# A change to a kernel

A Trainium2 kernel in raw Bass. Each change is traced through the code before it is run; then its result is given, and at the end why.

## The inputs

From the reference program:

~~~python
kernel_name = 'mk_early_fusion_embed_d1_tok_img768_r4_820302'
~~~

The reference program's inputs, by name, type and shape:

~~~text
x: float32 [32, 3, 96, 96]
x_txt: int32 [32, 32]
L0_tok_proj_w: float32 [192, 768]
L0_tok_proj_b: float32 [192]
L0_tok_pos_emb: float32 [36, 192]
L0_txt_weight: float32 [8000, 192]
L0_attn_w_q: float32 [192, 768]
L0_attn_w_k: float32 [192, 768]
L0_attn_w_v: float32 [192, 768]
L0_attn_w_o: float32 [768, 192]
L0_attn_b_o: float32 [192]
L0_ffn_Wg: float32 [192, 4]
L0_ffn_bg: float32 [4]
L0_ffn_We: float32 [4, 192, 8]
L0_ffn_be: float32 [4, 8]
L0_ffn_W1: float32 [4, 8, 192, 768]
L0_ffn_b1: float32 [4, 8, 768]
L0_ffn_W2: float32 [4, 8, 768, 192]
L0_ffn_b2: float32 [4, 8, 192]
~~~

## The kernel

This version passes the check below. Parts that the changes do not touch are left out, as marked.

~~~python
import concourse.bass as bass
from concourse import mybir
from contextlib import ExitStack
F32, F16, I32 = mybir.dt.float32, mybir.dt.float16, mybir.dt.int32
ALU, ACT, AX = mybir.AluOpType, mybir.ActivationFunctionType, mybir.AxisListType
P = 128
B, S_IMG, S_TXT = 32, 36, 32
S = S_IMG + S_TXT
N = B * S
NT = N // P
D = 192
DR = D - P
# ... lines 13 to 18 left out
G, E, KG, KE = 4, 8, 2, 4
GE = G * E
M = 768
KM = M // P
# ... lines 23 to 27 left out
XROW = D + GE
SLOTS = 18
GRAN = 2 * P
# ... lines 31 to 33 left out
def build(nc, io):
    ctx = ExitStack()
    with ctx:
        def sb(name, shape, dt=F32):
            return ctx.enter_context(nc.sbuf_tensor(name, shape, dt))
        def dram(name, shape, dt=F32):
            return nc.dram_tensor(name, shape, dt).ap()
        d = dict(h0=dram("h0_d", [N, D]), attn=dram("attn_d", [N, D]),
                 xrow=dram("xrow_d", [NPADDED, XROW]), b1s=dram("b1s_d", [2, GE, M], F16),
                 y=[dram("ya_d", [NPADDED, D]), dram("yb_d", [NPADDED, D])])
        ident = sb("ident", [P, P])
        ident16 = sb("ident16", [P, P], F16)
# ... lines 46 to 55 stand in the diff
    with ctx:
        def sb(name, shape, dt=F32):
            return ctx.enter_context(nc.sbuf_tensor(name, shape, dt))
        def sem(name):
            return ctx.enter_context(nc.semaphore(name))
        bank = [ctx.enter_context(nc.psum_tensor(f"fbank{i}", [P, 512], F32)) for i in range(8)]
        tbank = [bank[2 + i][:, :].bitcast(F16) for i in range(2)]
        xp = sb("xp", [P, KF, S_IMG * B])
        pw = sb("pw", [P, KF, D])
        pos = sb("pos", [P, IMG_TILES, D])
        pbias = sb("pbias", [P, D])
        emb = sb("emb", [P, IMG_TILES, D])
        ids = sb("ids", [P, TXT_TILES], I32)
        idf = sb("idf", [P, TXT_TILES])
        idc = sb("idc", [P, TXT_TILES], I32)
# ... lines 71 to 111 left out
        s_wh, s_wl = sem("wqkv_high"), sem("wqkv_low")
# ... lines 113 to 121 left out
        s_turn = sem("pool_turn")
# ... lines 123 to 127 left out
        def _(sp):
            sp.dma_start(ids[:, :], io["idsT"][:, :]).then_inc(s_idin, 16)
            sp.dma_start(pw[:, :, :], io["pwT"][:, :, :]).then_inc(s_pw, 16)
            for t in range(IMG_TILES):
                sp.dma_start(xp[:, :, P * t:P * t + P], io["xpT"][:, :, P * t:P * t + P]).then_inc(s_patch[t], 16)
                if t == 1:
                    sp.dma_start(pbias[:, :], io["L0_tok_proj_b"].partition_broadcast(P)).then_inc(s_pos, 16)
                    for a in range(SG):
                        src = io["L0_tok_pos_emb"].rearrange("(t a) d -> a t d", a=SG)[a]
                        sp.dma_start(pos[B * a:B * a + B, :, :], src.partition_broadcast(B)).then_inc(s_pos, 16)
            sp.dma_start(ident[:, :], io["ident"][:, :]).then_inc(s_id, 16)
            sp.dma_start(ident16[:, :], io["ident16"][:, :]).then_inc(s_id, 16)
            sp.dma_start(wqkv[:, :], io["wqkv"][0:P, :]).then_inc(s_w, 16)
            for k in range(2):
                sp.dma_start(wqkvr[DR * k:DR * k + DR, :], io["wqkv"][P:D, :]).then_inc(s_w, 16)
            sp.dma_start(wo[:, :, :], io["L0_attn_w_o"].rearrange("(c p) d -> p c d", p=P)).then_inc(s_w, 16)
            sp.dma_start(bo[:, :], io["L0_attn_b_o"].partition_broadcast(P)).then_inc(s_w, 16)
# ... lines 145 to 154 left out
            sp.sem_inc(s_aout, 16)
            with sp.Fori(0, NPAIR) as i:
                for b in range(2):
                    sp.wait_ge(s_wev, 2 * i + b + 2)
                    sp.dma_start(attn_d[bass.ds(i * S2 + b * S, S), :], ao[:, b, :]).then_inc(s_aout, 16)
            sp.wait_ge(s_aout, 16 * B + 16)
        @block.gpsimd
        def _(pool):
            pool.wait_ge(s_idc, 1)
            for t in range(TXT_TILES):
                pool.indirect_dma_start(words[:, t, :], None, io["L0_txt_weight"][:, :],
                                        bass.IndirectOffsetOnAxis(ap=idc[:, t:t + 1], axis=0)).then_inc(s_words, 16)
            pool.wait_ge(s_tev, len(TG))
            pool.wait_ge(s_pad, 3)
            def columns(dst, k, done):
                nc.gpsimd.tensor_copy(dst[:, :, :], xnT[:, :, bass.ds(k * S2, S2)]).then_inc(done, 1)
# ... lines 171 to 174 left out
            with pool.Fori(0, NPAIR - 1) as i:
                pool.wait_ge(s_pf, 8 * i + 8)
                pool.sem_inc(s_turn, 1)
                columns(xv, i + 1, s_xv)
                pool.wait_ge(s_pf, 8 * i + 12)
                pool.sem_inc(s_turn, 1)
# ... lines 181 to 183 left out
        def _(pe):
            pe.wait_ge(s_pw, 16)
            for t in range(IMG_TILES):
# ... lines 187 to 189 left out
                for k in range(KF):
                    mm = nc.tensor.matmul(bank[t % 2][:, 0:D], xp[:, k, P * t:P * t + P], pw[:, k, :],
# ... lines 192 to 194 left out
            for g, (t0, n) in enumerate(TG):
# ... lines 196 to 198 left out
                for j in range(n):
                    for c in range(3):
                        o = P * (3 * j + c)
                        tr = nc.tensor.transpose(tbank[g % 2][:, o:o + P], x16[:, t0 + j, P * c:P * c + P],
                                                 ident16[:, :])
                tr.then_inc(s_tp, 1)
            pe.wait_ge(s_w, 80)
            pe.wait_ge(s_wl, 3)
            pe.wait_ge(s_pad, 3)
            TERMS = ((wh, 0), (wh, 1), (wl, 0), (whr, 2), (wlr, 2))
            def project_qk(k):
                pe.wait_ge(s_xq, k + 1)
                for f in range(4):
                    if not (isinstance(k, int) and 8 * k + f < 2):
                        pe.wait_ge(s_pev, 8 * k + f - 1)
                    for j in range(3):
                        c = 3 * f + j
                        for n, (w, x) in enumerate(TERMS):
                            mm = nc.tensor.matmul(bank[6 + f % 2][:, S2 * j:S2 * j + S2], w[:, P * c:P * c + P],
                                                  xq[:, x, :], start=(n == 0), stop=(n == len(TERMS) - 1))
                    mm.then_inc(s_pf, 1)
            def project_v(k):
                pe.wait_ge(s_xv, k + 1)
                for f in range(4):
                    b, half = divmod(f, 2)
# ... lines 224 to 267 left out
            def attend(k, first=False):
                transpose_probs(k)
                for b in range(2):
                    if not first:
# ... lines 272 to 279 left out
            attend(0, first=True)
            prepare(1)
            with pe.Fori(1, NPAIR - 1) as i:
# ... lines 283 to 288 left out
        def _(act):
# ... lines 290 to 295 left out
            for g, (t0, n) in enumerate(TG):
                act.wait_ge(s_xn, t0 + n)
                nc.scalar.copy(x16[:, t0:t0 + n, 0:P], xn[:, t0:t0 + n, 0:P])
                nc.scalar.copy(x16[:, t0:t0 + n, 2 * P:2 * P + DR], xn[:, t0:t0 + n, P:D]).then_inc(s_xh, 1)
            def copy_qk(k):
                for f in range(4):
                    act.wait_ge(s_pf, 8 * k + f + 1)
                    nc.scalar.mul(qk[:, 3 * f:3 * f + 3, :], bank[6 + f % 2][:, 0:3 * S2], 1 / WSCALE).then_inc(s_pev, 1)
            def copy_v(k, f):
                b, half = divmod(f, 2)
                act.wait_ge(s_pf, 8 * k + 4 + f + 1)
                w = INNER // 2
                nc.scalar.mul(v[:, b, w * half:w * half + w], bank[6 + f % 2][0:S, 0:w], 1 / WSCALE).then_inc(s_pev, 1)
            def exponentials(k, b):
                act.wait_ge(s_df, 2 * k + b + 1)
                nc.scalar.activation(ex[:, b], diff[:, b], ACT.Exp, scale=float(DH) ** -0.5).then_inc(s_ex, 1)
            def copy_output(k, b):
                act.wait_ge(s_wf, 2 * k + b + 1)
                act.wait_ge(s_aout, 32 * k + 16)
                nc.scalar.mul(ao[:, b, :], bank[5][0:S, 0:D], 1 / WSCALE).then_inc(s_wev, 1)
            def attend(k, first=False):
                for b in range(2):
                    act.wait_ge(s_ptf, 2 * k + b + 1)
                    for odd in range(2):
                        cp = nc.scalar.copy(probT[:, b, odd], bank[2 * b + odd][0:S, 0:HEADS_COLS])
                    cp.then_inc(s_ptev, 1)
                for b in range(2):
                    if not first:
                        copy_output(k - 1, b)
                    act.wait_ge(s_hf, 2 * k + b + 1)
                    nc.scalar.copy(hTh[:, b], bank[4][:, 0:HEADS_COLS]).then_inc(s_hh, 1)
# ... lines 327 to 332 left out
            act.sem_inc(s_wev, 1)
            copy_qk(0)
            prepare(0)
            attend(0, first=True)
            prepare(1)
            with act.Fori(1, NPAIR - 1) as i:
# ... lines 339 to 344 left out
        def _(dve):
            n = [0]
            def link(ins):
                n[0] += 1
                ins.then_inc(s_chain, 1)
                dve.wait_ge(s_chain, n[0])
            nc.vector.memset(eps[:, :], LN_EPS).then_inc(s_pad, 1)
            nc.vector.memset(xnT[:, :, N:N + S2], 0.0).then_inc(s_pad, 1)
            nc.vector.memset(wlr[DR:P, :], 0.0).then_inc(s_pad, 1)
            dve.wait_ge(s_idin, 16)
            link(nc.vector.tensor_copy(idf[:, :], ids[:, :]))
            nc.vector.tensor_scalar(idc[:, :], idf[:, :], 0.0, float(VOCAB - 1), ALU.max, ALU.min).then_inc(s_idc, 1)
            link(nc.vector.tensor_scalar(inside[:, :], idf[:, :], 0.0, None, ALU.is_ge))
            link(nc.vector.scalar_tensor_tensor(out=inside[:, :], in0=idf[:, :], scalar=float(VOCAB - 1),
                                                in1=inside[:, :], op0=ALU.is_le, op1=ALU.mult))
            dve.wait_ge(s_pos, 16 * (1 + SG))
            link(nc.vector.tensor_tensor(pos[:, :, :], pos[:, :, :],
                                         pbias[:, :].unsqueeze(1).broadcast_to([P, IMG_TILES, D]), ALU.add))
            for t in range(IMG_TILES):
                dve.wait_ge(s_pe, t + 1)
                nc.vector.tensor_tensor(emb[:, t, :], bank[t % 2][:, 0:D], pos[:, t, :], ALU.add).then_inc(s_emb, 1)
# ... lines 366 to 370 left out
            for n_, (low, high, raw, rows) in enumerate(((wl, wh, wqkv, P), (wlr, whr, wqkvr, DR), (wol, woh, wo, P))):
                dve.wait_ge(s_wh, n_ + 1)
                nc.vector.scalar_tensor_tensor(out=low[0:rows], in0=raw[0:rows], scalar=WSCALE,
                                               in1=high[0:rows], op0=ALU.mult, op1=ALU.subtract).then_inc(s_wl, 1)
# ... lines 375 to 382 left out
            for g, (t0, cnt) in enumerate(TG):
                dve.wait_ge(s_xh, g + 1)
                ts = slice(t0, t0 + cnt)
                nc.vector.tensor_tensor(x16[:, ts, P:2 * P], xn[:, ts, 0:P], x16[:, ts, 0:P], ALU.subtract)
                nc.vector.tensor_tensor(x16[:, ts, 2 * P + DR:2 * D], xn[:, ts, P:D], x16[:, ts, 2 * P:2 * P + DR],
                                        ALU.subtract).then_inc(s_x16, 1)
# ... lines 389 to 392 left out
            nc.vector.tensor_tensor(h0[:], h0[:], bo[:, :].unsqueeze(1).broadcast_to([P, NT, D]), ALU.add)
            def softmax(k):
                for b in range(2):
                    dve.wait_ge(s_sf, 2 * k + b + 1)
                    for odd in range(2):
                        sc = bank[2 * b + odd][0:S, 0:HEADS_COLS].rearrange("q (h k) -> q h k", k=S)
# ... lines 399 to 401 left out
                    for odd in range(2):
                        sc = bank[2 * b + odd][0:S, 0:HEADS_COLS].rearrange("q (h k) -> q h k", k=S)
                        sub = nc.vector.tensor_tensor(diff[:, b, odd], sc,
                                                      mx[:, b, odd, :].unsqueeze(2).broadcast_to([S, HP, S]),
                                                      ALU.subtract)
                    sub.then_inc(s_df, 1)
                for b in range(2):
                    dve.wait_ge(s_ex, 2 * k + b + 1)
                    nc.vector.tensor_reduce(den[:, b], ex[:, b], AX.X, ALU.add).then_inc(s_ach, 1)
# ... lines 411 to 416 left out
            def low_heads(k):
                for b in range(2):
                    dve.wait_ge(s_hh, 2 * k + b + 1)
                    nc.vector.tensor_tensor(hTl[:, b], bank[4][:, 0:HEADS_COLS].rearrange("q (h k) -> q h k", k=S),
                                            hTh[:, b], ALU.subtract).then_inc(s_hev, 1)
            dve.sem_inc(s_hev, 1)
            softmax(0)
            with dve.Fori(0, NPAIR - 1) as i:
                low_heads(i)
                softmax(i + 1)
            low_heads(NPAIR - 1)
def layer_norm(nc, dve, link, h, stats, mv, rstd, xn, s_var, s_std, s_xn):
    for t in range(NT):
        last = nc.vector.bn_stats(stats[:, t, :], h[:, t, :])
    link(last)
    for t in range(NT):
        last = nc.vector.bn_aggr(mv[:, t, :], stats[:, t, :])
    last.then_inc(s_var, 1)
    dve.wait_ge(s_std, 1)
    link(nc.vector.reciprocal(rstd[:, :], rstd[:, :]))
# ... lines 437 to 443 stand in the diff
            return ctx.enter_context(nc.sbuf_tensor(name, shape, dt))
        def sem(name):
            return ctx.enter_context(nc.semaphore(name))
        bank = [ctx.enter_context(nc.psum_tensor(f"rbank{i}", [P, 512], F32)) for i in range(8)]
        NR = G + GE
        TE = NT * GE
        at = sb("at", [P, NT, D])
        wr = sb("wr", [P, NR])
        wrr = sb("wrr", [DR, NR])
        br = sb("br", [P, NR])
# ... lines 454 to 465 left out
        xTr = sb("x2Tr", [DR, NT, P])
# ... lines 467 to 477 left out
        before = sb("before", [P, NT + 1, GE], F16)
# ... lines 479 to 481 left out
        pos_i = sb("pos_i", [P, GE, NT], I32)
        place_i = sb("place_i", [P, GE, NT], I32)
# ... lines 484 to 488 left out
        rhs = sb("rhs", [P, GE, NT, SLOTS], F16)
# ... lines 490 to 492 left out
        rhs_e = sb("rhs_e", [P, 2, NT, SLOTS], F16)
        codes = sb("codes", [P, GE * SLOTS])
        pos_code = sb("pos_code", [P, GE * SLOTS])
        pad_row = sb("pad_row", [P, 1])
        empty = sb("empty", [P, GE * SLOTS])
        tot = sb("tot", [1, GE])
        tot_i = sb("tot_i", [1, GE], I32)
# ... lines 500 to 521 left out
        def _(sp):
            for k, (t0, t1) in enumerate(AG):
                sp.dma_start(at[:, t0:t1, :], d["attn"].rearrange("(p t) d -> p t d", t=NT)[:, t0:t1, :]).then_inc(s_att[k], 16)
            sp.dma_start(b1[:, :], io["b1"][:, :]).then_inc(s_b1in, 16)
            for dst, src in ((wr, io["wr"][0:P, :]), (wrr, io["wr"][P:D, :]), (br, io["br"].partition_broadcast(P)),
                             (b2, io["b2"][:, :]), (ltri, io["ltri"][:, :]), (ones, io["ones"][:, :]),
                             (iota, io["iota"]), (code, io["code"][:, :]), (pad_row, io["pad_row"][:, :]),
                             (earlier, io["earlier"][:, :])):
# ... lines 530 to 546 left out
        def _(act):
# ... lines 548 to 551 left out
            nc.scalar.copy(x16[:, :, 2 * P:2 * P + DR], xn[:, :, P:D]).then_inc(s_hi, 1)
            for n, (x, ex) in enumerate(((gl, exp_g), (el, exp_e))):
# ... lines 554 to 556 left out
            with act.Fori(0, GE // 2) as e_pair:
                e = e_pair * 2
                for par in range(2):
                    if par == 0:
                        act.wait_ge(s_lf, e + 1)
                    nc.scalar.copy(place_e[:, par, :], place[:, bass.ds(e + par, 1), :]).then_inc(s_stage, 1)
                    nc.scalar.copy(rhs_e[:, par], rhs[:, bass.ds(e + par, 1)]).then_inc(s_stage, 1)
        @block.tensor
        def _(pe):
            for g, (t0, n) in enumerate(TG):
                pe.wait_ge(s_xn, t0 + n)
                for part, (rows, lo) in enumerate(((P, 0), (DR, P))):
                    if g >= 1:
                        pe.wait_ge(s_tev, 2 * g - 1 + part)
                    for j in range(n):
                        tr = nc.tensor.transpose(bank[part][0:rows, P * j:P * j + P],
                                                 xn[:, t0 + j, lo:lo + rows], ident[:, :])
# ... lines 574 to 576 left out
            for k, (t0, n) in enumerate(LG):
                for t in range(t0, t0 + n):
                    o = NR * (t - t0)
                    nc.tensor.matmul(bank[2 + k][:, o:o + NR], xT[:, t, :], wr[:, :], start=True, stop=False)
                    mm = nc.tensor.matmul(bank[2 + k][:, o:o + NR], xTr[:, t, :], wrr[:, :], start=False, stop=True)
                mm.then_inc(s_lg, 1)
            pe.wait_ge(s_bef, 1)
            for k, (t0, n) in enumerate(LG):
                for t in range(t0, t0 + n):
                    o = GE * (t - t0)
                    nc.tensor.matmul(bank[4 + k][:, o:o + GE], ltri[:, :], mask[:, t].rearrange("p g e -> p (g e)"),
                                     start=True, stop=False)
                    nc.tensor.matmul(bank[4 + k][:, o:o + GE], ones[:, :], before[:, t, :], start=False, stop=True)
            nc.tensor.matmul(bank[6][:, 0:GE], ones[:, :], before[:, NT, :], start=True, stop=True).then_inc(s_pos, 1)
            for g, (t0, n) in enumerate(TG):
                if g >= 1:
                    pe.wait_ge(s_ctev, g)
                for j in range(n):
                    tr = nc.tensor.transpose(bank[7][0:GE, P * j:P * j + P],
                                             comb[:, t0 + j].rearrange("p g e -> p (g e)"), ident[:, :])
                tr.then_inc(s_ct, 1)
            pe.wait_ge(s_ctev, len(TG))
            for t in range(NT):
                if t >= 2:
                    pe.wait_ge(s_b2ev, t - 1)
                nc.tensor.matmul(bank[t % 2][:, 0:D], combT[:, t, :], b2[:, :], start=True, stop=True).then_inc(s_b2f, 1)
            pe.sem_inc(s_lf, 1)
            with pe.Fori(0, GE // 2) as e_pair:
                e = e_pair * 2
                for par in range(2):
                    pe.wait_ge(s_oh, e + par + 1)
                    for t in range(NT):
                        mm = nc.tensor.matmul(bank[2 + par][:, 0:SLOTS], one_hot[:, par, :, t], rhs_e[:, par, t, :],
# ... lines 610 to 612 left out
        def _(dve):
            n = [0]
            def link(ins):
                n[0] += 1
                ins.then_inc(s_chain, 1)
                dve.wait_ge(s_chain, n[0])
# ... lines 619 to 621 left out
            nc.vector.scalar_tensor_tensor(out=b1l[:, :], in0=b1[:, :], scalar=WSCALE, in1=b1h[:, :],
                                           op0=ALU.mult, op1=ALU.subtract).then_inc(s_b1, 1)
            for k, (t0, t1) in enumerate(AG):
                dve.wait_ge(s_att[k], 16)
                last = nc.vector.tensor_tensor(h[:, t0:t1], h[:, t0:t1], at[:, t0:t1], ALU.add)
            link(last)
            layer_norm(nc, dve, link, h, stats, mv, rstd, xn, s_var, s_std, s_xn)
            for g, (t0, cnt) in enumerate(TG):
                for part, (rows, dst) in enumerate(((P, xT), (DR, xTr))):
                    dve.wait_ge(s_tp, 2 * g + part + 1)
                    nc.vector.tensor_copy(dst[0:rows, t0:t0 + cnt, :],
                                          bank[part][0:rows, 0:P * cnt].rearrange("q (t p) -> q t p", p=P)).then_inc(s_tev, 1)
            dve.wait_ge(s_hi, 1)
            nc.vector.tensor_tensor(x16[:, :, P:2 * P], xn[:, :, 0:P], x16[:, :, 0:P], ALU.subtract)
            nc.vector.tensor_tensor(x16[:, :, 2 * P + DR:2 * D], xn[:, :, P:D], x16[:, :, 2 * P:2 * P + DR],
                                    ALU.subtract)
            dve.wait_ge(s_in, 160)
            for k, (t0, cnt) in enumerate(LG):
                dve.wait_ge(s_lg, k + 1)
                lg = bank[2 + k][:, 0:NR * cnt].rearrange("p (t r) -> p t r", r=NR)
                nc.vector.tensor_tensor(gl[:, t0:t0 + cnt, 0, :], lg[:, :, 0:G],
                                        br[:, 0:G].unsqueeze(1).broadcast_to([P, cnt, G]), ALU.add)
                last = nc.vector.tensor_tensor(el[:, t0:t0 + cnt].rearrange("p t g e -> p t (g e)"), lg[:, :, G:NR],
                                               br[:, G:NR].unsqueeze(1).broadcast_to([P, cnt, GE]), ALU.add)
            link(last)
            def shift_and_rank(x, cmp, rank, top, width):
# ... lines 648 to 650 left out
                for j in range(width):
                    for lo, hi, op in ((0, j, ALU.is_gt), (j + 1, width, ALU.is_ge)):
                        if lo < hi:
                            last = nc.vector.tensor_tensor(
                                cmp[:, :, :, lo:hi, j], x[:, :, :, j:j + 1].broadcast_to(shape[:3] + [hi - lo]),
                                x[:, :, :, lo:hi], op)
                link(last)
                link(nc.vector.tensor_reduce(rank[:], cmp[:], AX.X, ALU.add))
                nc.vector.tensor_tensor(x[:], x[:], top[:].unsqueeze(3).broadcast_to(shape), ALU.subtract).then_inc(s_dif, 1)
            def gates(ex, rank, total, k):
                shape = list(ex.shape)
                link(nc.vector.tensor_scalar(rank[:], rank[:], float(k), None, ALU.is_lt))
                link(nc.vector.tensor_tensor(ex[:], ex[:], rank[:], ALU.mult))
                link(nc.vector.tensor_reduce(total[:], ex[:], AX.X, ALU.add))
                link(nc.vector.reciprocal(total[:], total[:]))
                link(nc.vector.tensor_tensor(ex[:], ex[:], total[:].unsqueeze(3).broadcast_to(shape), ALU.mult))
# ... lines 667 to 679 left out
            for t in range(NT):
                last = nc.vector.tensor_tensor(before[:, t + 1, :], before[:, t, :],
                                               mask[:, t].rearrange("p g e -> p (g e)"), ALU.add)
                if t < NT - 1:
                    link(last)
            last.then_inc(s_bef, 1)
            nc.vector.tensor_copy(mask_f[:], mask[:].rearrange("p t g e -> p (g e) t"))
            nc.vector.tensor_copy(code_b[:], code[:, :].unsqueeze(1).broadcast_to([P, GE, NT]))
            nc.vector.memset(rhs[:, :, :, NT:SLOTS], 0.0)
            dve.wait_ge(s_pos, 1)
            for k, (t0, cnt) in enumerate(LG):
                last = nc.vector.tensor_copy(pos_i[:, :, t0:t0 + cnt],
                                             bank[4 + k][:, 0:GE * cnt].rearrange("p (t e) -> p e t", e=GE))
            link(last)
            nc.vector.tensor_scalar(place_i[:], pos_i[:], P - 1, None, ALU.bitwise_and)
            link(nc.vector.tensor_scalar(pos_i[:], pos_i[:], P.bit_length() - 1, None, ALU.arith_shift_right))
            link(nc.vector.tensor_copy(tile_of[:], pos_i[:]))
            link(nc.vector.scalar_tensor_tensor(out=place[:], in0=place_i[:], scalar=1.0, in1=mask_f[:],
                                                op0=ALU.add, op1=ALU.mult))
            link(nc.vector.tensor_scalar(place[:], place[:], -1.0, None, ALU.add))
            for a in range(NT):
                last = nc.vector.scalar_tensor_tensor(out=rhs[:, :, :, a], in0=tile_of[:], scalar=float(a),
                                                      in1=code_b[:], op0=ALU.is_equal, op1=ALU.mult)
            last.then_inc(s_rhs, 1)
            link(nc.vector.tensor_scalar(tot[:, :], bank[6][0:1, 0:GE], float(GRAN - 1), None, ALU.add))
            link(nc.vector.tensor_copy(tot_i[:, :], tot[:, :]))
# ... lines 706 to 711 stand in the diff
                                         n_f[:, :].unsqueeze(1).broadcast_to(e2), ALU.mult))
            link(nc.vector.tensor_reduce(g0_f[:, :], prod[:, :].rearrange("o (a b) -> o a b", b=GE), AX.X, ALU.add))
            link(nc.vector.tensor_copy(gran0[:, :], g0_f[:, :]))
            for g, (t0, cnt) in enumerate(TG):
                dve.wait_ge(s_ct, g + 1)
                nc.vector.tensor_copy(combT[:, t0:t0 + cnt, :],
                                      bank[7][0:GE, 0:P * cnt].rearrange("q (t p) -> q t p", p=P)).then_inc(s_ctev, 1)
            for t in range(NT):
                dve.wait_ge(s_b2f, t + 1)
                nc.vector.tensor_tensor(h[:, t, :], h[:, t, :], bank[t % 2][:, 0:D], ALU.add).then_inc(s_b2ev, 1)
            with dve.Fori(0, GE // 2) as e_pair:
                e = e_pair * 2
                for par in range(2):
                    dve.wait_ge(s_stage, 2 * e + 2 * par + 2)
                    nc.vector.tensor_tensor(one_hot[:, par], place_e[:, par, :].unsqueeze(1).broadcast_to([P, P, NT]),
                                            iota[:, :, :], ALU.is_equal).then_inc(s_oh, 1)
                for par in range(2):
                    dve.wait_ge(s_lf, e + par + 2)
                    nc.vector.tensor_copy(codes[:, bass.ds((e + par) * SLOTS, SLOTS)],
                                          bank[2 + par][:, 0:SLOTS]).then_inc(s_lev, 1)
            dve.wait_ge(s_lev, GE)
            nc.vector.tensor_scalar(pos_code[:, :], codes[:, :], 0.0, None, ALU.is_gt)
            link(nc.vector.tensor_scalar(empty[:, :], codes[:, :], 0.0, pad_row[:, 0:1], ALU.is_equal, ALU.mult))
# ... lines 735 to 741 stand in the diff
            return ctx.enter_context(nc.sbuf_tensor(name, shape, dt))
        def sem(name):
            return ctx.enter_context(nc.semaphore(name))
        raw1 = sb("raw1", [P, M])
        raw1r = sb("raw1r", [P, M])
        raw2 = sb("raw2", [P, KM * D])
        w1h = [sb(f"w1h{i}", [P, M], F16) for i in range(2)]
        w1l = [sb(f"w1l{i}", [P, M], F16) for i in range(2)]
        w1hr = [sb(f"w1hr{i}", [P, M], F16) for i in range(2)]
        w1lb = [sb(f"w1lb{i}", [P, M], F16) for i in range(2)]
        w2h = [sb(f"w2h{i}", [P, KM * D], F16) for i in range(2)]
        w2l = [sb(f"w2l{i}", [P, KM * D], F16) for i in range(2)]
        BROW = (DR, DR + 32)
        KB = BROW[1] + 1
        xrow = [sb(f"xg{i}", [P, XROW]) for i in range(2)]
        xT = sb("xT", [P, 2, 3, P], F16)
        xTb = sb("xTb", [P, 2, P], F16)
        hid = [sb(f"hid{i}", [P, KM * P]) for i in range(2)]
        hidh = [sb(f"hidh{i}", [P, KM * P], F16) for i in range(2)]
        hidl = [sb(f"hidl{i}", [P, KM * P], F16) for i in range(2)]
        weight = sb("weight", [P, 2])
        part = [sb(f"part{i}", [P, D]) for i in range(2)]
# ... lines 764 to 769 stand in the diff
        ops = [ctx.enter_context(nc.psum_tensor(f"ops{i}", [P, 512], F32)) for i in range(2)]
# ... lines 771 to 781 stand in the diff
        s_y, s_fin, s_out = sem("sums_in"), sem("result_ready"), sem("result_stored")
# ... lines 783 to 797 stand in the diff
            def load(par, e, n):
                sp.dma_start(raw1[:, :], W1[bass.ds(e * D, P), :]).then_inc(s_raw, 16)
                for k in range(2):
                    sp.dma_start(raw1r[DR * k:DR * k + DR, :], W1[bass.ds(e * D + P, DR), :]).then_inc(s_raw, 16)
                sp.dma_start(raw2[:, :], W2[bass.ds(e, 1), :, :].rearrange("o p n -> (o p) n")).then_inc(s_raw, 16)
            def load_bias(par, e):
                for k in range(2):
                    sp.dma_start(w1lb[par][BROW[k]:BROW[k] + 1, :], d["b1s"][k, bass.ds(e, 1), :]).then_inc(s_bias[par], 16)
            load(0, 0, 0)
            sp.wait_ge(s_w3, 2)
            load_bias(0, 0)
            with sp.Fori(0, GE // 2) as e_pair:
                e0 = e_pair * 2
                for par in range(2):
                    after = (e0 + par + 1) % GE
                    sp.wait_ge(s_wl, e0 + par + 1)
                    load(1 - par, after, e0 + par + 1)
                    first = sp.value_load(gran0[0:1, bass.ds(e0 + par, 1)], min_val=0, max_val=MAXG)
                    sp.wait_ge(s_l2[1], first + 1)
                    load_bias(1 - par, after)
            total = sp.value_load(gran0[0:1, GE:GE + 1], min_val=GE, max_val=MAXG)
            for i in range(2):
                sp.wait_ge(s_put[i], total * 16 + 32 + 16 * i)
                sp.dma_start(ysum[i][:, :, :], d["y"][i][0:N, :].rearrange("(p t) d -> p t d", t=NT)).then_inc(s_y, 16)
            for par in range(2):
                sp.wait_ge(s_bias[par], GE * 16 + 32 * (1 - par))
            sp.wait_ge(s_fin, 1)
            sp.dma_start(io["out"].rearrange("(p t) d -> p t d", t=NT), ysum[0][:, :, :]).then_inc(s_out, 16)
            sp.wait_ge(s_out, 16)
        @block.gpsimd
        def _(pool):
            for at in (get_at, kept_at, *put_at):
                nc.gpsimd.iota(at[:, :], [[0, at.shape[1]]], base=N, channel_multiplier=1).then_inc(s_set, 1)
            pool.wait_ge(s_set, 6)
            def stand():
                pool.sem_inc(s_pool_turn, 1)
            def get():
                for i in range(2):
                    pool.indirect_dma_start(xrow[i][:, :], None, d["xrow"][:, :],
                                            bass.IndirectOffsetOnAxis(ap=get_at[:, i:i + 1], axis=0)).then_inc(s_get, 16)
            def put(i):
                pool.indirect_dma_start(d["y"][i][:, :], bass.IndirectOffsetOnAxis(ap=put_at[i][:, :], axis=0),
# ... lines 840 to 867 stand in the diff
            total = pool.value_load(gran0[0:1, GE:GE + 1], min_val=GE, max_val=MAXG)
            turn(total, None)
# ... lines 870 to 880 stand in the diff
            def transpose_x(n):
                pe.wait_ge(s_get, n * 32)
                for i in range(2):
                    for c in range(3):
                        tr = nc.tensor.transpose(xps[:, (3 * i + c) * P:(3 * i + c + 1) * P],
                                                 xrow[i][:, DR * c:DR * c + DR].bitcast(F16), ident16[:, :])
                tr.then_inc(s_xf, 1)
            def layer1(par, i):
                for bank_, c0, cn in PARTS:
                    for c in range(c0, c0 + cn):
                        o = hps[i][bank_][:, P * (c - c0):P * (c - c0) + P]
                        col = slice(P * c, P * c + P)
                        terms = ((w1h[par][:, col], xT[:, i, 0, :]), (w1h[par][:, col], xT[:, i, 1, :]),
                                 (w1l[par][:, col], xT[:, i, 0, :]), (w1hr[par][:, col], xT[:, i, 2, :]),
                                 (w1lb[par][0:KB, col], xTb[0:KB, i, :]))
                        for k, (w, x) in enumerate(terms):
                            mm = nc.tensor.matmul(o, w, x, start=(k == 0), stop=(k == len(terms) - 1))
                    mm.then_inc(s_l1, 1)
            def layer2(par, i, g):
                for n, (bank_, c0, cn) in enumerate(PARTS):
                    pe.wait_ge(s_hl, g * 4 + (2 * i + n + 1))
                    for c in range(c0, c0 + cn):
                        col, wcol = slice(P * c, P * c + P), slice(D * c, D * c + D)
                        for a, w in ((hidh, w2h), (hidh, w2l), (hidl, w2h)):
                            mm = nc.tensor.matmul(ops[i][:, 0:D], a[i][:, col], w[par][:, wcol],
# ... lines 906 to 929 stand in the diff
                act.wait_ge(s_raw, n * 64)
                if first is not None:
                    act.wait_ge(s_l2[1], first + 1)
# ... lines 933 to 939 stand in the diff
                        act.wait_ge(s_l1, g * 4 + (2 * i + n + 1))
                        cols = slice(P * c0, P * (c0 + cn))
# ... lines 942 to 959 stand in the diff
                nc.vector.tensor_copy(xT[:], px)
                nc.vector.tensor_copy(xTb[0:DR, :, :], px[0:DR, :, 2, :]).then_inc(s_xt, 1)
                for i in range(2):
                    last = nc.vector.tensor_copy(wall[:, i, :], xrow[i][:, D:XROW])
                last.then_inc(s_used, 1)
            def evacuate(i, g):
                dve.wait_ge(s_l2[i], g + 2)
# ... lines 967 to 975 stand in the diff
                        dve.wait_ge(s_h, g * 4 + (2 * i + n + 1))
                        cols = slice(P * c0, P * (c0 + cn))
                        nc.vector.tensor_tensor(hidl[i][:, cols], hid[i][:, cols], hidh[i][:, cols],
                                                ALU.subtract).then_inc(s_hl, 1)
# ... lines 980 to 986 stand in the diff
                nc.vector.memset(w1lb[i][DR:P, :], 0.0).then_inc(s_w3, 1)
            nc.vector.memset(xTb[DR:P, :, :], 0.0).then_inc(s_w3, 1)
            dve.wait_ge(s_w3, 3)
            for r in BROW:
                nc.vector.memset(xTb[r:r + 1, :, :], 1.0).then_inc(s_xtb, 1)
# ... lines 992 to 1000 stand in the diff
            nc.vector.tensor_tensor(ysum[0][:], ysum[0][:], ysum[1][:], ALU.add).then_inc(s_fin, 1)
def kernel(x, x_txt, L0_tok_proj_w, L0_tok_proj_b, L0_tok_pos_emb, L0_txt_weight, L0_attn_w_q, L0_attn_w_k,
           L0_attn_w_v, L0_attn_w_o, L0_attn_b_o, L0_ffn_Wg, L0_ffn_bg, L0_ffn_We, L0_ffn_be, L0_ffn_W1,
           L0_ffn_b1, L0_ffn_W2, L0_ffn_b2):
    import numpy as np
    import concourse.bacc as bacc
    from concourse.bass_utils import run_bass_kernel_spmd
    a = np.asarray
    side = 16
    edge = 96 // side
    patches = a(x).reshape(B, 3, edge, side, edge, side).transpose(3, 5, 1, 2, 4, 0).reshape(KF, P, S_IMG * B)
    token = np.arange(N).reshape(P, NT) - HALF_N
    arrays = {
# ... lines 1014 to 1024 left out
        "ident": np.eye(P, dtype=np.float32), "ident16": np.eye(P, dtype=np.float16),
# ... lines 1026 to 1032 left out
    io, inputs = {}, {}
    for name, value in arrays.items():
        value = np.ascontiguousarray(value)
        inputs[f"in_{name}"] = value
        io[name] = nc.dram_tensor(f"in_{name}", value.shape, mybir.dt.from_np(value.dtype), kind="ExternalInput").ap()
    io["out"] = nc.dram_tensor("out", [N, D], F32, kind="ExternalOutput").ap()
    build(nc, io)
    r = run_bass_kernel_spmd(nc, [inputs], core_ids=[0])
    return r.results[0]["out"].reshape(B, S, D)
~~~

## The check

Each version is built for the chip and then run in the instruction-level simulator with its race detector on. The run must end, and the outputs must be finite and agree with the reference within bounds. A version can fail by a data race, a semaphore race, a deadlock, NaN or inf, wrong values, a read of memory that it has not written, or a refusal by the build. The simulator fills memory that was never written with NaN and refuses most reads of bytes that still belong to an earlier tile. The race detector takes semaphore waits and drains, with what follows from them, as order. Queue order serves between TensorE's matmuls and transposes, except in the row-tile case below; on another engine it does not order a compute instruction's write after an earlier compute instruction's read, whatever the distance. It also counts as data races, when nothing orders them, two engines on one PSUM bank and 32-partition quadrant, reads included; two matmuls from different row tiles of one tiling mode into one bank and quadrant; and two Pool instructions in which different Q7 cores both read or both write the same 16 partitions, the cores being counted from each operand's start partition. A wait on an engine's compute instruction covers its earlier compute instructions. Most reads of SBUF or PSUM bytes last written under another tensor's name are refused, padding included.

## Change 1, to the kernel above

~~~diff
--- before.py
+++ after.py
@@ -46,10 +46,13 @@
         h = sb("h", [P, NT, D])
         slots = sb("slots", [P, GE * SLOTS], I32)
         n_gran = sb("n_gran", [1, GE], I32)
+        n_full = sb("n_full", [1, GE], I32)
+        n_half = sb("n_half", [1, GE], I32)
         gran0 = sb("gran0", [1, GE + 1], I32)
+        tables = n_gran, n_full, n_half, gran0
         front(nc, io, ident, ident16, h, d)
-        route(nc, io, ident, h, d, slots, n_gran, gran0)
-        experts(nc, io, ident16, h, d, slots, n_gran, gran0)
+        route(nc, io, ident, h, d, slots, tables)
+        experts(nc, io, ident16, h, d, slots, tables)
 def front(nc, io, ident, ident16, h0, d):
     h0_d, attn_d = d["h0"], d["attn"]
     ctx = ExitStack()
@@ -437,7 +440,8 @@
     for t in range(NT):
         nc.vector.tensor_scalar(xn[:, t, :], h[:, t, :], mv[:, t, 0:1], rstd[:, t:t + 1],
                                 ALU.subtract, ALU.mult).then_inc(s_xn, 1)
-def route(nc, io, ident, h, d, slots, n_gran, gran0):
+def route(nc, io, ident, h, d, slots, tables):
+    n_gran, n_full, n_half, gran0 = tables
     ctx = ExitStack()
     with ctx:
         def sb(name, shape, dt=F32):
@@ -706,6 +710,10 @@
             link(nc.vector.tensor_scalar(tot_i[:, :], tot_i[:, :], GRAN.bit_length() - 1, None, ALU.arith_shift_right))
             link(nc.vector.tensor_scalar(n_f[:, :], tot_i[:, :], 1.0, None, ALU.max))
             link(nc.vector.tensor_copy(n_gran[:, :], n_f[:, :]))
+            link(nc.vector.tensor_scalar(tot[:, :], bank[6][0:1, 0:GE], float(P - 1), None, ALU.add))
+            link(nc.vector.tensor_copy(tot_i[:, :], tot[:, :]))
+            link(nc.vector.tensor_scalar(n_full[:, :], tot_i[:, :], GRAN.bit_length() - 1, None, ALU.arith_shift_right))
+            link(nc.vector.tensor_tensor(n_half[:, :], n_gran[:, :], n_full[:, :], ALU.subtract))
             e2 = [1, GE + 1, GE]
             link(nc.vector.tensor_tensor(prod[:, :].rearrange("o (a b) -> o a b", b=GE),
                                          earlier[:, :].rearrange("o (a b) -> o a b", b=GE),
@@ -735,7 +743,8 @@
             link(nc.vector.tensor_tensor(codes[:, :], codes[:, :], pos_code[:, :], ALU.subtract))
             nc.vector.scalar_tensor_tensor(out=slots[:, :], in0=codes[:, :], scalar=float(HALF_N), in1=empty[:, :],
                                            op0=ALU.add, op1=ALU.add)
-def experts(nc, io, ident16, h, d, slots, n_gran, gran0):
+def experts(nc, io, ident16, h, d, slots, tables):
+    n_gran, n_full, n_half, gran0 = tables
     ctx = ExitStack()
     with ctx:
         def sb(name, shape, dt=F32):
@@ -764,6 +773,7 @@
         wall = sb("wall", [P, 2, GE])
         get_at = sb("get_at", [P, 2], I32)
         kept_at = sb("kept_at", [P, 2], I32)
+        last_at = sb("last_at", [P, 1], I32)
         put_at = [sb(f"put_at{i}", [P, 1], I32) for i in range(2)]
         ysum = [sb(f"ysum{i}", [P, NT, D]) for i in range(2)]
         hps = [[ctx.enter_context(nc.psum_tensor(f"hps{i}{j}", [P, 512], F32)) for j in range(2)] for i in range(2)]
@@ -771,11 +781,11 @@
         xps = ctx.enter_context(nc.psum_tensor("xps", [P, 1024], F16))
         PARTS = ((0, 0, 4), (1, 4, 2))
         s_raw, s_bias = sem("raw_weights_in"), [sem("b1_rows_in0"), sem("b1_rows_in1")]
-        s_w3, s_xtb, s_set = sem("bias_pads_zeroed"), sem("ones_rows_set"), sem("first_puts_set")
+        s_w3, s_bz, s_xtb, s_set = sem("bias_pads_zeroed"), sem("banks_zeroed"), sem("ones_rows_set"), sem("first_puts_set")
         s_wh, s_wl = sem("weights_high"), sem("weights_low")
         s_idx, s_get = sem("indices_copied"), sem("rows_gathered")
         s_c, s_used = sem("weights_taken"), sem("rows_used")
-        s_pool_turn, s_pe_turn = sem("pool_turn"), sem("pe_turn")
+        s_pool_turn, s_pe_turn, s_dve_turn = sem("pool_turn"), sem("pe_turn"), sem("dve_turn")
         s_xf, s_xt = sem("x_transposed"), sem("xT_copied")
         s_l1, s_hh, s_h, s_hl = sem("hidden_full"), sem("hidden_high"), sem("hidden_ready"), sem("hidden_low")
         s_l2, s_ev, s_put = ([sem(f"{w}{i}") for i in range(2)] for w in ("out_full", "part_ready", "part_added"))
@@ -783,15 +793,20 @@
         block = ctx.enter_context(nc.Block())
         W1 = io["W1"]
         W2 = io["W2"]
-        def over_granules(eng, body, per_expert=lambda par, e, g: None):
+        def over_granules(eng, body, split=None):
             with eng.Fori(0, GE // 2) as e_pair:
                 e0 = e_pair * 2
                 for par in range(2):
                     first = eng.value_load(gran0[0:1, bass.ds(e0 + par, 1)], min_val=0, max_val=MAXG)
                     count = eng.value_load(n_gran[0:1, bass.ds(e0 + par, 1)], min_val=1, max_val=SLOTS // 2)
-                    per_expert(par, e0 + par, first)
-                    with eng.Fori(0, count) as j:
-                        body(par, e0 + par, first + j, j)
+                    if split is None:
+                        with eng.Fori(0, count) as j:
+                            body(par, e0 + par, first + j, j)
+                    else:
+                        body(par, e0 + par, first, 0, split)
+                        with eng.If(count > 1):
+                            with eng.Fori(1, count) as j:
+                                body(par, e0 + par, first + j, j)
         MAXG = N * KG * KE // GRAN + GE
         @block.sync
         def _(sp):
@@ -840,28 +855,27 @@
                                         part[i][:, :], None, compute_op=ALU.add).then_inc(s_put[i], 16)
             def turn(n, new_rows):
                 pool.wait_ge(s_used, n + 1)
-                pool.wait_ge(s_put[1], n * 16 + 16)
                 stand()
-                nc.gpsimd.tensor_copy(put_at[1][:, :], kept_at[:, 1:2]).then_inc(s_idx, 1)
-                pool.wait_ge(s_idx, n * 4 + 1)
+                nc.gpsimd.tensor_copy(last_at[:, :], kept_at[:, 1:2]).then_inc(s_idx, 1)
+                pool.wait_ge(s_idx, n * 5 + 1)
                 stand()
                 nc.gpsimd.tensor_copy(kept_at[:, :], get_at[:, :]).then_inc(s_idx, 1)
-                pool.wait_ge(s_idx, n * 4 + 2)
+                pool.wait_ge(s_idx, n * 5 + 2)
                 stand()
                 if new_rows is not None:
                     nc.gpsimd.tensor_copy(get_at[:, :], new_rows).then_inc(s_idx, 1)
-                    pool.wait_ge(s_idx, n * 4 + 3)
+                    pool.wait_ge(s_idx, n * 5 + 3)
                     stand()
                 get()
-                pool.wait_ge(s_ev[1], n + 1)
-                pool.wait_ge(s_put[0], n * 16 + 16)
-                stand()
-                put(1)
-                nc.gpsimd.tensor_copy(put_at[0][:, :], kept_at[:, 0:1]).then_inc(s_idx, 1)
-                pool.wait_ge(s_idx, n * 4 + (3 if new_rows is None else 4))
-                pool.wait_ge(s_ev[0], n + 1)
-                stand()
-                put(0)
+                done = n * 5 + (2 if new_rows is None else 3)
+                for i, rows, step in ((1, last_at[:, :], 1), (0, kept_at[:, 0:1], 2)):
+                    pool.wait_ge(s_put[i], n * 16 + 16)
+                    stand()
+                    nc.gpsimd.tensor_copy(put_at[i][:, :], rows).then_inc(s_idx, 1)
+                    pool.wait_ge(s_idx, done + step)
+                    pool.wait_ge(s_ev[i], n + 1)
+                    stand()
+                    put(i)
             for i in range(2):
                 put(i)
             over_granules(pool, lambda par, e, g, j: turn(g, slots[:, bass.ds(e * SLOTS + j * 2, 2)]))
@@ -870,11 +884,11 @@
             pool.wait_ge(s_put[1], total * 16 + 32)
             stand()
             nc.gpsimd.tensor_copy(put_at[1][:, :], kept_at[:, 1:2]).then_inc(s_idx, 1)
-            pool.wait_ge(s_idx, total * 4 + 4)
+            pool.wait_ge(s_idx, total * 5 + 5)
             pool.wait_ge(s_ev[1], total + 2)
             stand()
             put(1)
-            pool.wait_ge(s_pool_turn, total * 6 + 7)
+            pool.wait_ge(s_pool_turn, total * 7 + 8)
             pool.wait_ge(s_pe_turn, GE)
         @block.tensor
         def _(pe):
@@ -906,24 +920,45 @@
                                                   start=(c == 0 and a is hidh and w is w2h),
                                                   stop=(c == KM - 1 and a is hidl))
                 mm.then_inc(s_l2[i], 1)
-            def start_expert(par, e, first):
-                pe.wait_ge(s_wl, e + 1)
-                pe.wait_ge(s_bias[par], (e - par) * 16 + 32)
-                pe.sem_inc(s_pe_turn, 1)
-            def body(par, e, g, j):
+            def granule(par, g, full):
                 pe.wait_ge(s_xt, g + 1)
                 layer1(par, 0)
-                layer1(par, 1)
+                if full:
+                    layer1(par, 1)
+                else:
+                    pe.wait_ge(s_l1, g * 4 + 2)
+                    pe.sem_inc(s_l1, 1)
+                    pe.wait_ge(s_l1, g * 4 + 3)
+                    pe.sem_inc(s_l1, 1)
                 pe.wait_ge(s_ev[0], g + 1)
                 layer2(par, 0, g)
                 transpose_x(g + 2)
                 pe.wait_ge(s_ev[1], g + 2)
-                layer2(par, 1, g)
+                if full:
+                    layer2(par, 1, g)
+                else:
+                    pe.wait_ge(s_hl, g * 4 + 4)
+                    pe.sem_inc(s_l2[1], 1)
             for i in range(2):
                 pe.sem_inc(s_l2[i], 1)
             pe.wait_ge(s_xtb, 2)
+            pe.wait_ge(s_bz, 3)
             transpose_x(1)
-            over_granules(pe, body, start_expert)
+            with pe.Fori(0, GE // 2) as e_pair:
+                e0 = e_pair * 2
+                for par in range(2):
+                    e = e0 + par
+                    first = pe.value_load(gran0[0:1, bass.ds(e, 1)], min_val=0, max_val=MAXG)
+                    full = pe.value_load(n_full[0:1, bass.ds(e, 1)], min_val=0, max_val=SLOTS // 2)
+                    half = pe.value_load(n_half[0:1, bass.ds(e, 1)], min_val=0, max_val=1)
+                    pe.wait_ge(s_wl, e + 1)
+                    pe.wait_ge(s_bias[par], e0 * 16 + 32)
+                    pe.sem_inc(s_pe_turn, 1)
+                    with pe.If(full > 0):
+                        with pe.Fori(0, full) as j:
+                            granule(par, first + j, True)
+                    with pe.If(half > 0):
+                        granule(par, first + full, False)
         @block.scalar
         def _(act):
             def split_high(par, n, first):
@@ -933,7 +968,7 @@
                 nc.scalar.mul(w1h[par][:, :], raw1[:, :], WSCALE).then_inc(s_wh, 1)
                 nc.scalar.mul(w1hr[par][:, :], raw1r[:, :], WSCALE).then_inc(s_wh, 1)
                 nc.scalar.mul(w2h[par][:, :], raw2[:, :], WSCALE).then_inc(s_wh, 1)
-            def body(par, e, g, j):
+            def body(par, e, g, j, split=False):
                 for i in range(2):
                     act.wait_ge(s_l2[i], g + 1)
                     for n, (bank_, c0, cn) in enumerate(PARTS):
@@ -942,18 +977,22 @@
                         nc.scalar.activation(hidh[i][:, cols], hps[i][bank_][:, 0:P * cn], ACT.Gelu, scale=1.0 / WSCALE)
                         nc.scalar.activation(hid[i][:, cols], hps[i][bank_][:, 0:P * cn], ACT.Gelu,
                                              scale=1.0 / WSCALE).then_inc(s_h, 1)
+                if split:
+                    split_high(1 - par, e + 2, g)
             split_high(0, 1, None)
-            over_granules(act, body, lambda par, e, first: split_high(1 - par, e + 2, first))
+            over_granules(act, body, split=True)
         @block.vector
         def _(dve):
-            def split_low(par, n):
-                for k, (low, high, raw) in enumerate(((w1l[par][:, :], w1h[par][:, :], raw1[:, :]),
-                                                      (w1lb[par][0:DR, :], w1hr[par][0:DR, :], raw1r[0:DR, :]),
-                                                      (w2l[par][:, :], w2h[par][:, :], raw2[:, :]))):
+            def split_low(par, n, steps=(0, 1, 2)):
+                for k in steps:
+                    low, high, raw = ((w1l[par][:, :], w1h[par][:, :], raw1[:, :]),
+                                      (w1lb[par][0:DR, :], w1hr[par][0:DR, :], raw1r[0:DR, :]),
+                                      (w2l[par][:, :], w2h[par][:, :], raw2[:, :]))[k]
                     dve.wait_ge(s_wh, (n - 1) * 3 + k + 1)
                     last = nc.vector.scalar_tensor_tensor(out=low, in0=raw, scalar=WSCALE, in1=high,
                                                           op0=ALU.mult, op1=ALU.subtract)
-                last.then_inc(s_wl, 1)
+                if 2 in steps:
+                    last.then_inc(s_wl, 1)
             def copy_x(n):
                 dve.wait_ge(s_xf, n)
                 px = xps[:, 0:6 * P].rearrange("q (i c p) -> q i c p", i=2, c=3)
@@ -967,9 +1006,10 @@
                 dve.wait_ge(s_put[i], g * 16 + 32 + 16 * i)
                 nc.vector.tensor_scalar(part[i][:, :], ops[i][:, 0:D], weight[:, i:i + 1], 1.0 / WSCALE,
                                         ALU.mult, ALU.mult).then_inc(s_ev[i], 1)
-            def body(par, e, g, j):
+            def body(par, e, g, j, split=False):
                 dve.wait_ge(s_used, g + 2)
                 dve.wait_ge(s_ev[1], g + 2)
+                dve.sem_inc(s_dve_turn, 1)
                 nc.vector.tensor_copy(weight[:, :].unsqueeze(2), wall[:, :, bass.ds(e, 1)]).then_inc(s_c, 1)
                 for i in range(2):
                     for n, (bank_, c0, cn) in enumerate(PARTS):
@@ -980,7 +1020,11 @@
                 dve.wait_ge(s_c, g + 1)
                 evacuate(0, g)
                 copy_x(g + 2)
+                if split:
+                    split_low(1 - par, e + 2, (0,))
                 evacuate(1, g)
+                if split:
+                    split_low(1 - par, e + 2, (1, 2))
             for i in range(2):
                 nc.vector.memset(part[i][:, :], 0.0).then_inc(s_set, 1)
             for i in range(2):
@@ -992,9 +1036,13 @@
             dve.sem_inc(s_used, 1)
             for i in range(2):
                 dve.sem_inc(s_ev[i], 1 + i)
+            for bank_ in (*hps[1], ops[1]):
+                nc.vector.memset(bank_[:, :], 0.0).then_inc(s_bz, 1)
             split_low(0, 1)
             copy_x(1)
-            over_granules(dve, body, lambda par, e, first: split_low(1 - par, e + 2))
+            over_granules(dve, body, split=True)
+            total = dve.value_load(gran0[0:1, GE:GE + 1], min_val=GE, max_val=MAXG)
+            dve.wait_ge(s_dve_turn, total)
             dve.wait_ge(s_y, 32)
             nc.vector.tensor_tensor(ysum[1][:], ysum[1][:], h[:], ALU.add).then_inc(s_set, 1)
             dve.wait_ge(s_set, 7)
~~~

### Trace

1. Hunks in order.
   - `build`: adds `n_full`, `n_half` (`[1, GE]` int32) and the tuple `tables`.
   - `route`: unpacks `tables`. It adds four linked DVE instructions that reuse `tot`, `tot_i` and `bank[6]`.
   - `experts`: adds `last_at`, `s_bz`, `s_dve_turn`. `over_granules` gains `split`, which peels granule 0 and puts an `If` round the rest.
   - Pool `turn`: takes `last_at`, five `s_idx` increments and other stands. The end waits become `total * 5 + 5` and `total * 7 + 8`.
   - PE: `granule(par, g, full)`, with the half form skipping `layer1(par, 1)` and `layer2(par, 1, g)`; its own expert loop; a wait on `s_bz`.
   - ACT and DVE: weight splitting moves into the first granule. DVE clears `hps[1]` and `ops[1]` and counts `s_dve_turn`.

2. Counts in `route`. `n_full = (tot + 127) >> 8` and `n_gran = max(1, (tot + 255) >> 8)`.
   - tot 0 gives 0 full and 1 half; 128 gives 0 and 1; 129 gives 1 and 0; 256 gives 1 and 0; 257 gives 1 and 1.
   - Positions map to slots by `pos >> 7`, and granule j takes slot columns 2j and 2j+1. A remainder of at most 128 therefore leaves column 2j+1 empty, so the skipped half holds only pad rows.
   - `tot` and `tot_i` are rewritten after linked readers, and the DVE waits on `s_chain` each time. `bank[6]` was finished under `s_pos`, with no printed later PE write. The float add and int32 shift have the forms already used. Closed.

3. Pool `s_idx`. Turn 0 counts 1 (`last_at`), 2 (`kept_at`), 3 (`get_at`), then done = 3, giving 4 and 5. Turn n starts at 5n. The last turn, with `None`, gives 5·total + 1, +2, then done = 5·total + 2, giving +3 and +4. The final copy gives +5. Every wait meets exactly the preceding copy.

4. Do the rows still match the parts?
   - Before turn n, `kept_at` holds granule n−2, so `last_at` does too. `s_ev[1]` starts at 2, and `evacuate(1, g)` brings it to g + 3; a wait for n + 1 is granule n−2. Match.
   - `kept_at` then holds n−1, and `s_ev[0] >= n + 1` is `evacuate(0, n−1)`. Match.
   - `put_at[i]` is written after `s_put[i] >= 16n + 16`, the earlier puts complete: one initial and n more. `last_at` is first written from `kept_at`, whose iota is waited on by `s_set >= 6`.
   - `get_at` is overwritten after `s_used >= n + 1`, which follows its gather's completion.

5. Stands. Per turn: four up to `get`, and two for each of the two puts, so 8; the `None` turn has 7 and the tail 2. The total is 8·total + 9, but the wait is `total * 7 + 8`. Can this hang or race? It asks for less than what is there. All increments are Pool's own `sem_inc`, and the wait stands after them in Pool's program, with no other engine touching `s_pool_turn`. No memory access depends on it. Other final increments also go unwaited: `s_used` ends at total + 2 while its largest wait is total + 1. It looks like a miscount without effect, though some risk remains if the detector wants an exact count.

6. Half granule, `s_l1`. From 4g, `layer1(par, 0)` brings 4g + 2. PE waits for that, adds one, waits for 4g + 3, adds one: 4g + 4. ACT's four waits, 4g + 1 to 4g + 4, are all met, and in order, since each `sem_inc` follows the matmul completions.

7. What does ACT read from `hps[1]` then? Either zeros or an earlier full granule's sums. The memsets increment `s_bz`, and PE's `pe.wait_ge(s_bz, 3)` precedes every increment of `s_l1` that ACT waits on. They cover the whole banks, so nothing unwritten is read. The values are finite.

8. Half granule, `s_l2[1]`. The PSUM page of the Trainium skill warns that a sequencer increment can fire while a matmul is in flight. Does `pe.sem_inc(s_l2[1], 1)` therefore release too much?
   - Before it stands `pe.wait_ge(s_hl, g * 4 + 4)`: DVE has formed `hidl`, so ACT is done with `hps` and `layer1(par, 0)` has finished. ACT had also waited for `s_l2[1] >= g + 1`, so the previous increment had landed.
   - `layer2(par, 0, g)` may still be running. Does ACT's next `split_high` overwrite its `w2h`? In its body of granule g + 1, ACT first waits for `s_l2[0] >= g + 2`, the increment of exactly that `layer2`. The split comes after that loop. Closed.
   - DVE writes `w1l`, `w1lb`, `w2l` only after `s_wh`, which follows those ACT waits.
   - SP's `load_bias` waits only for `s_l2[1] >= first + 1`. It touches `w1lb`, read by `layer1` alone, which `s_hl` covers.

9. Buffers after a half granule. ACT overwrites `hid[1]`, `hidh[1]` after `s_l2[1]`, which stands after DVE's reads through `s_hl`. PE's next `layer1(par, 1)` writes `hps[1]` after the same wait. `ops[1]` is read by `evacuate(1, g)`; PE next writes it after `s_ev[1] >= g' + 2`. No bank has two engines at once. The DVE memset of `ops[1]` reaches its DVE read through `s_bz`, PE and `s_l2[1]`.

10. Cycle in the moved splitting? Expert e, first granule g: DVE runs `copy_x(g + 2)`, then waits for `s_wh`. ACT's split needs `s_raw >= 64(e + 2)`; SP issues that load after `s_wl >= e + 1`, from the preceding expert. PE needs `s_wl >= e + 2` only for expert e + 1. For e = 7, 9·64 is one initial plus eight loads. `transpose_x(g + 2)` needs turn g + 1's gather, which needs `s_used >= g + 2` and turn g's puts: `s_ev[0] >= g + 1`, `s_ev[1] >= g + 1`, both earlier. No cycle.

11. `evacuate(1, g)` needs `s_put[1] >= 16g + 48`, that is the initial put and turns 0 to g + 1; turn g + 1's put needs only `s_ev[1] >= g + 2`. Good. `s_dve_turn` gets one per granule and the wait is `total`, which is exact.

12. The peeled loop visits j = 0, then 1 to count − 1. PE visits `first` to `first + full − 1`, then `first + full`. Both cover every granule once. `If` on a register comparison is an ordinary form. PSUM stays at seven banks.

13. Weighing: the riskiest access is the next expert's ACT write into `w2h` after a half granule, closed by `act.wait_ge(s_l2[i], g + 1)` at i = 0. The low `s_pool_turn` constant is the one loose count and orders no data. Garbage in the skipped half goes only to pad rows. The forecast is a pass.

Verdict before the run: it passes the check (chance of passing: 74 in 100).

### Result

The version passed the check.

## Why change 1 passed

A near version failed with a semaphore race:

~~~text
SemaphoreRace: Activation (I-3290) waits for semaphore $200 hidden_full >= 5, which can be met by PE (I-2878) (incremented it to 5) and also by PE (I-2889) (incremented it to 7): on hardware the wait may pass after either.
~~~

From that version to this one:

~~~diff
--- before.py
+++ after.py
@@ -786,5 +786,5 @@
         s_idx, s_get = sem("indices_copied"), sem("rows_gathered")
         s_c, s_used = sem("weights_taken"), sem("rows_used")
-        s_pool_turn, s_pe_turn = sem("pool_turn"), sem("pe_turn")
+        s_pool_turn, s_pe_turn, s_dve_turn = sem("pool_turn"), sem("pe_turn"), sem("dve_turn")
         s_xf, s_xt = sem("x_transposed"), sem("xT_copied")
         s_l1, s_hh, s_h, s_hl = sem("hidden_full"), sem("hidden_high"), sem("hidden_ready"), sem("hidden_low")
@@ -927,5 +927,7 @@
                     layer1(par, 1)
                 else:
+                    pe.wait_ge(s_l1, g * 4 + 2)
                     pe.sem_inc(s_l1, 1)
+                    pe.wait_ge(s_l1, g * 4 + 3)
                     pe.sem_inc(s_l1, 1)
                 pe.wait_ge(s_ev[0], g + 1)
@@ -1008,4 +1010,5 @@
                 dve.wait_ge(s_used, g + 2)
                 dve.wait_ge(s_ev[1], g + 2)
+                dve.sem_inc(s_dve_turn, 1)
                 nc.vector.tensor_copy(weight[:, :].unsqueeze(2), wall[:, :, bass.ds(e, 1)]).then_inc(s_c, 1)
                 for i in range(2):
@@ -1039,4 +1042,6 @@
             copy_x(1)
             over_granules(dve, body, split=True)
+            total = dve.value_load(gran0[0:1, GE:GE + 1], min_val=GE, max_val=MAXG)
+            dve.wait_ge(s_dve_turn, total)
             dve.wait_ge(s_y, 32)
             nc.vector.tensor_tensor(ysum[1][:], ysum[1][:], h[:], ALU.add).then_inc(s_set, 1)
~~~

The change was most likely to break at the half granule's hand counts on `s_l1`. `layer1(par, 0)` raises it through two `mm.then_inc(s_l1, 1)`, which fire when matmuls complete. The `pe.sem_inc(s_l1, 1)` lines are sequencer instructions. The PSUM page of the Trainium skill states that the sequencer waits only for dispatch of earlier work, so such an increment can fire while a matmul is in flight.

The near version lacked `pe.wait_ge(s_l1, g * 4 + 2)` and `pe.wait_ge(s_l1, g * 4 + 3)`. Its message has Activation waiting for `hidden_full >= 5`. That is g = 1, i = 0, n = 0 in `act.wait_ge(s_l1, g * 4 + (2 * i + n + 1))`. The increment to 5 is likely the first part's matmul. The one to 7 (4 + 2 + 1) is likely the first hand count, which could supply the 5 early, before that part's sums were complete.

With the waits, both matmul increments land before the first hand count, and that lands before the second. Counts 4g + 1 to 4g + 4 then each have one source. The deciding rule comes from the message and agrees with that page. The simulator pass does not show the chip's behaviour; that is not run.

The trace in hindsight. The forecast was right. Step 6 decided it: two matmul increments to 4g + 2, a wait, one hand count, a wait at 4g + 3, another, giving 4g + 4. Step 8 applied the skill's dispatch warning to `s_l2[1]`, where `pe.wait_ge(s_hl, g * 4 + 4)` stands first.

Step 5's recount holds: 8 stands per full turn, 7 in the `None` turn and 2 in the tail give 8·total + 9, against a wait for 7·total + 8. The result settles that doubt for the checker: the low constant is accepted. Step 13 named the `w2h` overwrite as riskiest, whereas the near run failed at the place closed in step 6.

To carry over. When a skipped branch replaces matmul completion increments by sequencer `sem_inc` on the same semaphore, check that each hand increment is ordered after the increments that a consumer's wait counts, for example by a wait for the exact count so far, or after that consumer's wait itself, so that no consumer's wait can be met by it early.
